# Both layer-norm normalisations moved from the Vector engine to the Scalar engine, with the per-row factors prepared on GpSimd

A Trainium2 kernel in raw Bass, reviewed for correctness before it was run.

## The reference

~~~python
import numpy as np
import jax
import jax.numpy as jnp
def _softmax(x, axis=-1):
    return jax.nn.softmax(x, axis=axis)
def _gelu(x):
    return jax.nn.gelu(x, approximate=True)
def _silu(x):
    return jax.nn.silu(x)
def _sigmoid(x):
    return jax.nn.sigmoid(x)
def _layernorm(x, axis=-1, eps=1e-05):
    m = jnp.mean(x, axis=axis, keepdims=True)
    v = jnp.var(x, axis=axis, keepdims=True)
    return (x - m) / jnp.sqrt(v + eps)
def _scatter_add(tgt, idx, src, axis=0):
    return tgt.at[idx].add(src)
def _segment_sum(src, seg, n):
    return jax.ops.segment_sum(src, seg, n)
kernel_name = 'mk_seq_preln_d1_jaxref_r4_1eb070'
def setup_inputs(seed: int=0):
    np.random.seed(seed)
    _w = jnp.asarray
    def _L0_attn_setup():
        import jax, jax.numpy as jnp
        import numpy as np
        import math
        B, N, E, D = (4, 2048, 256, 64)
        key = jax.random.key(seed)
        kx, kq, kk, kv, ko = jax.random.split(key, 5)
        x = jax.random.normal(kx, (B, N, E), dtype=jnp.float32)
        wq = jnp.sign(jax.random.normal(kq, (D, E), dtype=jnp.float32)) / math.sqrt(E)
        wk = jnp.sign(jax.random.normal(kk, (D, E), dtype=jnp.float32)) / math.sqrt(E)
        wv = jnp.sign(jax.random.normal(kv, (D, E), dtype=jnp.float32)) / math.sqrt(E)
        wo = jnp.sign(jax.random.normal(ko, (E, D), dtype=jnp.float32)) / math.sqrt(D)
        return {'x': x, 'wq': wq, 'wk': wk, 'wv': wv, 'wo': wo}
    _L0_attn_in = _L0_attn_setup()
    def _L0_ffn_setup():
        import jax, jax.numpy as jnp
        import numpy as np
        from jax import lax
        H = 256
        E = 8
        E_MLP = E - 4
        TOP_K = 2
        I = 128
        KC = 4
        SHARED_SCALE = 1.0
        key = jax.random.key(seed)
        ks = jax.random.split(key, 8)
        B, S = (4, 1024)
        s_h = 1.0 / np.sqrt(H)
        s_i = 1.0 / np.sqrt(I)
        return {'hidden_states': jax.random.normal(ks[0], (B, S, H), dtype=jnp.float32), 'Wr': jax.random.normal(ks[1], (H, E), dtype=jnp.float32) * s_h, 'router_bias': jnp.zeros((E,), dtype=jnp.float32), 'Wg': jax.random.normal(ks[2], (E_MLP, H, I), dtype=jnp.float32) * s_h, 'Wu': jax.random.normal(ks[3], (E_MLP, H, I), dtype=jnp.float32) * s_h, 'Wd': jax.random.normal(ks[4], (E_MLP, I, H), dtype=jnp.float32) * s_i, 'conv_w': jax.random.normal(ks[5], (KC, 1, H), dtype=jnp.float32) * (1.0 / np.sqrt(KC)), 'conv_b': jnp.zeros((H,), dtype=jnp.float32)}
    _L0_ffn_in = _L0_ffn_setup()
    _d = {'L0_attn_x': _L0_attn_in['x'], 'L0_attn_wq': _L0_attn_in['wq'], 'L0_attn_wk': _L0_attn_in['wk'], 'L0_attn_wv': _L0_attn_in['wv'], 'L0_attn_wo': _L0_attn_in['wo'], 'L0_ffn_Wr': _L0_ffn_in['Wr'], 'L0_ffn_router_bias': _L0_ffn_in['router_bias'], 'L0_ffn_Wg': _L0_ffn_in['Wg'], 'L0_ffn_Wu': _L0_ffn_in['Wu'], 'L0_ffn_Wd': _L0_ffn_in['Wd'], 'L0_ffn_conv_w': _L0_ffn_in['conv_w'], 'L0_ffn_conv_b': _L0_ffn_in['conv_b']}
    _x0 = _d['L0_attn_x']
    _d['L0_attn_x'] = jax.random.normal(jax.random.fold_in(jax.random.key(seed), 1), (8, 2048, 256), dtype=_x0.dtype)
    del _x0
    return _d
def reference(L0_attn_x, L0_attn_wq, L0_attn_wk, L0_attn_wv, L0_attn_wo, L0_ffn_Wr, L0_ffn_router_bias, L0_ffn_Wg, L0_ffn_Wu, L0_ffn_Wd, L0_ffn_conv_w, L0_ffn_conv_b):
    def _L0_attn_ref(x, wq, wk, wv, wo):
        import jax, jax.numpy as jnp
        import numpy as np
        import math
        B, N, E, D = (4, 2048, 256, 64)
        Q = jnp.einsum('bne,de->bnd', x, wq)
        K = jnp.einsum('bne,de->bnd', x, wk)
        V = jnp.einsum('bne,de->bnd', x, wv)
        energy = jnp.einsum('bnd,bne->bde', K, V)
        context = jnp.einsum('bnd,bde->bne', Q, energy)
        context = context * jnp.asarray(math.sqrt(3.0 / D), dtype=context.dtype)
        out = jnp.einsum('bnd,ed->bne', context, wo)
        return out
    def _L0_ffn_ref(hidden_states, Wr, router_bias, Wg, Wu, Wd, conv_w, conv_b):
        import jax, jax.numpy as jnp
        import numpy as np
        from jax import lax
        H = 256
        E = 8
        E_MLP = E - 4
        TOP_K = 2
        I = 128
        KC = 4
        SHARED_SCALE = 1.0
        B, S, Hd = hidden_states.shape
        T = B * S
        x = hidden_states.reshape(T, Hd)
        scores = jax.nn.sigmoid(x @ Wr)
        _, idx = lax.top_k(scores + router_bias, TOP_K)
        w = jnp.take_along_axis(scores, idx, axis=-1)
        w = w / (jnp.sum(w, axis=-1, keepdims=True) + 1e-09)
        cw = jnp.zeros((T, E), dtype=x.dtype).at[jnp.arange(T)[:, None], idx].add(w)
        g = jnp.einsum('th,ehi->tei', x, Wg)
        u = jnp.einsum('th,ehi->tei', x, Wu)
        hid = jax.nn.silu(g) * u
        mlp_out = jnp.einsum('tei,eih->teh', hid, Wd)
        routed = jnp.einsum('te,teh->th', cw[:, :E_MLP], mlp_out)
        routed = routed + cw[:, E_MLP:E_MLP + 1] * x
        routed = routed + cw[:, E_MLP + 2:E_MLP + 3] * x
        routed = routed + cw[:, E_MLP + 3:E_MLP + 4] * jax.nn.relu(x)
        routed = routed.reshape(B, S, Hd)
        shared = lax.conv_general_dilated(hidden_states, conv_w, window_strides=(1,), padding=[(KC - 1, 0)], dimension_numbers=('NHC', 'HIO', 'NHC'), feature_group_count=Hd) + conv_b
        return routed + SHARED_SCALE * shared
    x = L0_attn_x
    x = x + _L0_attn_ref(_layernorm(x, axis=-1), L0_attn_wq, L0_attn_wk, L0_attn_wv, L0_attn_wo)
    x = x + _L0_ffn_ref(_layernorm(x, axis=-1), L0_ffn_Wr, L0_ffn_router_bias, L0_ffn_Wg, L0_ffn_Wu, L0_ffn_Wd, L0_ffn_conv_w, L0_ffn_conv_b)
    return x
_drawn_inputs = setup_inputs
def setup_inputs(seed=0):
    import zlib
    import numpy as np
    out = dict(_drawn_inputs(seed))
    spreads = {'L0_ffn_router_bias': (0.0, 0.8), 'L0_ffn_conv_b': (0.0, 0.8)}
    factors = {'L0_ffn_Wr': 8.0,
     'L0_ffn_Wg': 8.0,
     'L0_ffn_Wu': 8.0,
     'L0_ffn_Wd': 8.0,
     'L0_ffn_conv_w': 8.0}
    for name, (base, spread) in spreads.items():
        noise = np.random.default_rng([zlib.crc32(name.encode()), seed]).standard_normal(out[name].shape)
        drawn = base * np.exp(spread * noise) if base else spread * noise
        out[name] = jnp.asarray(drawn.astype(out[name].dtype))
    for name, factor in factors.items():
        out[name] = (out[name] * factor).astype(out[name].dtype)
    return out
~~~

## The kernel before

This version passed the check below.

Parts that the change does not touch are left out, as marked.

~~~python
import math
from contextlib import ExitStack
import concourse.bass as bass
from concourse import mybir
F32 = mybir.dt.float32
F32R = mybir.dt.float32r
U32 = mybir.dt.uint32
ALU = mybir.AluOpType
ACT = mybir.ActivationFunctionType
AXX = mybir.AxisListType.X
P = 128
LAG = {"L": 0, "A": 1, "X": 4, "B": 5, "R": 6, "C": 7, "Y": 8}
UNROLL = 4
EPS_LN = 1e-5
EPS_W = 1e-9
class Step:
    def __init__(self, r, s, groups):
        self.r, self.s, self.groups = r, s, groups
        self.peeled = isinstance(r, int)
    def on(self, stage):
        return not self.peeled or 0 <= UNROLL * self.r + self.s - LAG[stage] < self.groups
    def was_on(self, stage):
        return not self.peeled or 0 <= UNROLL * self.r + self.s - 1 - LAG[stage] < self.groups
    def later(self, stage, n):
        return not self.peeled or UNROLL * self.r + self.s - LAG[stage] >= n
    def first(self, stage):
# ... lines 27 to 46 left out
    def chain(self):
        return self.first("B") and self.on("B")
GU_BANK = [k % 3 for k in range(8)]
def program(nc, x, wq, wkT, wvT, woT, wr, rbias, wg, wu, wd, convwb, cw_rows, out):
    T, H = x.shape
    D = wq.shape[0]
    NE = wr.shape[1]
    EM, _, I = wg.shape
    KC = convwb.shape[1] - 1
    HC = H // P
    TG = 4
    GT = TG * P
    NG = T // GT
    SCALE = math.sqrt(3.0 / D)
    assert D == 64 and I == P and HC == 2 and NG % UNROLL == 0
    ROUNDS = (NG + max(LAG.values())) // UNROLL
    LOOP = (LAG["Y"] // UNROLL, NG // UNROLL)
# ... lines 64 to 66 left out
    with ctx:
        def sb(name, shape, dt=F32):
            return ctx.enter_context(nc.sbuf_tensor(name, shape, dt))
        def bank(name):
            return ctx.enter_context(nc.psum_tensor(name, [P, 512], F32))
        def sem(name):
            return ctx.enter_context(nc.semaphore(name))
        wq_sb = sb("wq_sb", [D, H])
        wkT_sb = sb("wkT_sb", [P, HC, D])
        wvT_sb = sb("wvT_sb", [P, HC, D])
        woT_sb = sb("woT_sb", [D, H])
        wr_sb = sb("wr_sb", [P, HC, NE])
        wgu_hi = sb("wgu_hi", [P, 2, EM, HC, I], F32R)
        wgu_lo = sb("wgu_lo", [P, 2, EM, HC, I], F32R)
        wd_hi = sb("wd_hi", [P, EM, H], F32R)
        wd_lo = sb("wd_lo", [P, EM, H], F32R)
        conv_w = sb("conv_w", [P, HC, KC + 1])
        bias8 = sb("bias8", [P, NE])
        ident = sb("ident", [P, P])
        ident_r = sb("ident_r", [P, P], F32R)
        iota_u = sb("iota_u", [P, NE], U32)
        iota_f = sb("iota_f", [P, NE])
        tick = sb("tick", [1, 1])
        eps_ln = sb("eps_ln", [P, TG])
        half_neg = sb("half_neg", [P, TG])
        inv_e = sb("inv_e", [P, TG * NE])
        xa = sb("xa", [P, 2, TG, H])
        stats1 = sb("stats1", [P, TG, 6])
        mv1 = sb("mv1", [P, TG, 2])
        rstd1 = sb("rstd1", [P, TG])
        xn = sb("xn", [P, TG, H])
        xn_hi = sb("xn_hi", [P, 2, TG, H], F32R)
        xn_lo = sb("xn_lo", [P, 2, TG, H], F32R)
        xnT_hi = sb("xnT_hi", [P, 4, HC, GT], F32R)
        xnT_lo = sb("xnT_lo", [P, 4, HC, GT], F32R)
        gram = sb("gram", [P, HC, H])
        p1 = sb("p1", [P, HC, D])
        et = sb("et", [D, D])
        ff = sb("ff", [D, H])
        m_hi = sb("m_hi", [P, HC, H], F32R)
        m_lo = sb("m_lo", [P, HC, H], F32R)
        acc = sb("acc", [P, 4, TG, H])
        stats2 = sb("stats2", [P, TG, 6])
        mv2 = sb("mv2", [P, TG, 2])
        rstd2 = sb("rstd2", [P, TG])
        x2 = sb("x2", [P, 2, TG, H])
        PAD = KC - 1
        x2T = sb("x2T", [P, 2, HC, PAD + GT])
        x2T_hi = sb("x2T_hi", [P, 2, HC, GT], F32R)
        x2T_lo = sb("x2T_lo", [P, 2, HC, GT], F32R)
        logits = sb("logits", [P, TG * NE])
        enx = sb("enx", [P, TG * NE])
        den = sb("den", [P, TG * NE])
        score = sb("score", [P, TG, NE])
        biased = sb("biased", [P, TG, NE])
        top8 = sb("top8", [P, TG, 8])
        idx8 = sb("idx8", [P, TG, 8], U32)
        idxf = sb("idxf", [P, TG, 2])
        hot = sb("hot", [P, 2, TG, NE])
        chosen = sb("chosen", [P, TG, NE])
        raw = sb("raw", [P, TG, NE])
        wsum = sb("wsum", [P, TG])
        wsum_eps = sb("wsum_eps", [P, TG])
# ... lines 130 to 148 left out
        xa_loaded = [sem(f"xa_loaded{k}") for k in range(2)]
        acc_loaded = [sem(f"acc_loaded{k}") for k in range(4)]
        out_stored = [sem(f"out_stored{k}") for k in range(4)]
        cw_stored = sem("cw_stored")
        cwb_loaded = [sem(f"cwb_loaded{k}") for k in range(2)]
        zeroed = sem("zeroed")
        ident_ready = sem("ident_ready")
        identr_ready = sem("identr_ready")
        const_ready = sem("const_ready")
        iota_ready = sem("iota_ready")
        iotaf_ready = sem("iotaf_ready")
        whi_ready = sem("whi_ready")
        wlo_ready = sem("wlo_ready")
        stat1 = sem("stat1")
        aggr1 = sem("aggr1")
        veps1 = sem("veps1")
        rstd1_ready = sem("rstd1_ready")
        xn_ready = sem("xn_ready")
        xnhi_ready = sem("xnhi_ready")
        xnlo_ready = sem("xnlo_ready")
        gram_done = sem("gram_done")
        gram_out = sem("gram_out")
        gramT_done, gramT_out = sem("gramT_done"), sem("gramT_out")
        p1_done, p1_out = sem("p1_done"), sem("p1_out")
        et_done, et_out = sem("et_done"), sem("et_out")
        f_done, f_out = sem("f_done"), sem("f_out")
        m_done, mhi_out, mlo_out = sem("m_done"), sem("mhi_out"), sem("mlo_out")
        xnT_done = sem("xnT_done")
        xnT_out = sem("xnT_out")
        attn_done = sem("attn_done")
        x1_ready = sem("x1_ready")
        stat2 = sem("stat2")
        aggr2 = sem("aggr2")
        veps2 = sem("veps2")
        rstd2_ready = sem("rstd2_ready")
        x2_ready = sem("x2_ready")
        x2T_done = sem("x2T_done")
        x2T_ready = sem("x2T_ready")
        x2Thi_ready = sem("x2Thi_ready")
        x2Tlo_ready = sem("x2Tlo_ready")
        halo_ready = sem("halo_ready")
        router_done = sem("router_done")
        logits_ready = sem("logits_ready")
        enx_ready = sem("enx_ready")
        rt = sem("rt")
        cw_ready = sem("cw_ready")
        cwT_done = sem("cwT_done")
        cwT_ready = sem("cwT_ready")
        gu_done = sem("gu_done")
        gate_ready = sem("gate_ready")
        gatew_ready = sem("gatew_ready")
        hid_ready = sem("hid_ready")
        hidhi_ready = sem("hidhi_ready")
# ... lines 202 to 206 left out
        relu_ready = sem("relu_ready")
        relu_added = sem("relu_added")
        y_done = sem("y_done")
        out_ready = sem("out_ready")
        CT = HC * PAD
        XT = 2 * HC
        N_LOADS = 7 + 2 * EM + 1
        NSPLIT = 3
# ... lines 215 to 226 left out
        def _(sp):
            def load_x(st):
                if st.later("L", 2):
                    sp.wait_ge(xn_ready, st.before("L", TG, -TG))
                sp.dma_start(xa[:, st.slot("L", 2)], x_rows[:, bass.ds(st.group("L") * TG, TG), :])\
                    .then_inc(xa_loaded[st.slot("L", 2)], 16)
            load_x(Step(0, 0, NG))
# ... lines 234 to 245 left out
            def body(st):
                if st.on("L") and not (st.peeled and st.group("L") < 2):
                    load_x(st)
                if st.on("Y"):
                    k = st.slot("Y", 4)
                    for h in range(2):
                        sp.wait_ge(out_ready, st.before("Y", 2, h + 1))
                        sp.dma_start(out_rows[:, bass.ds(st.group("Y") * TG + 2 * h, 2), :],
                                     acc[:, k, 2 * h:2 * h + 2]).then_inc(out_stored[k], 16)
                if st.on("R"):
                    k = st.slot("R", 2)
                    rows = cw_rows[bass.ds(st.group("R"), 1)]
                    sp.wait_ge(cwT_ready, st.before("R", 1, 1))
                    sp.dma_start(rows.rearrange("a e n -> (a e) n"), cwT[:, :]).then_inc(cw_stored, 16)
                    sp.wait_ge(cw_stored, st.before("R", 16, 16))
                    if st.peeled and st.before("R") < 2:
                        sp.wait_ge(whi_ready, NSPLIT)
                        sp.wait_ge(wlo_ready, NSPLIT)
                    sp.dma_start(cwb[:, k].rearrange("p e n -> p (e n)"),
                                 rows.rearrange("a e n -> (a e n)").partition_broadcast(P))\
                        .then_inc(cwb_loaded[k], 16)
                if st.on("X"):
                    k = st.slot("X", 4)
                    if st.later("X", 4):
                        sp.wait_ge(out_stored[k], st.uses("X", 4, 32))
                    sp.dma_start(acc[:, k], x_rows[:, bass.ds(st.group("X") * TG, TG), :])\
                        .then_inc(acc_loaded[k], 16)
            steps(sp, body)
# ... lines 274 to 277 left out
        def _(pe):
# ... lines 279 to 282 left out
            def gate_up(st, k):
# ... lines 284 to 290 left out
                else:
                    ke, kw = divmod((6, 7, 5)[k], 2)
                    if st.later("C", 1):
                        pe.wait_ge((gate_ready, hid_ready)[kw], st.before("C", EM, ke + 1 - EM))
                for c in range(HC):
# ... lines 296 to 298 left out
            def down(st, stage, e):
                pe.wait_ge(hidlo_ready, st.before(stage, EM, e + 1))
                if e == 0 and st.later(stage, 1):
                    pe.wait_ge(out_ready, st.before(stage, 2))
                q = e % 2
                for h in range(2):
                    for k in range(2):
                        tok = slice((2 * h + k) * P, (2 * h + k + 1) * P)
                        last = three(ps_y[h][:, k * H:(k + 1) * H], hid_hi[:, q, tok], hid_lo[:, q, tok],
                                     wd_hi[:, e], wd_lo[:, e], e == 0 and k == 0, False)
                last.then_inc(down_done, 1)
            def conv_add(st):
# ... lines 311 to 320 left out
            def gram_matrix(st):
                pe.wait_ge(xnlo_ready, st.before("A", 1, 1))
                if st.first("A") and st.chain():
                    pe.wait_ge(gram_out, st.chains(2, 2))
                q = st.slot("A", 2)
                for t in range(TG):
                    start = st.first("A") and t == 0
                    stop = st.last("A") and t == TG - 1
                    three(ps_gram[:, 0:H], xn_hi[:, q, t, 0:P], xn_lo[:, q, t, 0:P],
                          xn_hi[:, q, t, :], xn_lo[:, q, t, :], start, stop)
# ... lines 331 to 333 left out
            def xn_transpose(st, part):
                src, q = (xn_hi, xn_lo)[part], st.slot("A", 2)
                for c in range(HC):
                    if part == 1:
                        pe.wait_ge(xnT_out, st.before("A", XT, c + 1))
                    elif c == 1 and st.on("R"):
                        pe.wait_ge(cwT_ready, st.before("R", 1, 1))
                    elif st.on("B"):
                        pe.wait_ge(x1_ready, st.before("B", 2, 2 - c))
                    elif st.later("A", 1):
                        pe.wait_ge(xnT_out, st.before("A", XT, c - 1))
                    for t in range(TG):
# ... lines 346 to 348 left out
            def x2_transpose(st, c):
                if c == 0:
                    pe.wait_ge(x2_ready, st.before("R", TG, TG))
                if st.was_on("A"):
                    pe.wait_ge(xnT_out, st.before("A", XT, c - 1))
# ... lines 354 to 357 left out
                for t in range(TG):
                    last = nc.tensor.transpose(ps_sh[c][:, t * P:(t + 1) * P],
                                               x2[:, st.slot("R", 2), t, c * P:(c + 1) * P], ident[:, :])
                last.then_inc(x2T_done, 1)
            def router(st):
                pe.wait_ge(x2T_ready, st.before("R", HC, HC))
# ... lines 364 to 371 left out
            def attention(st, h):
                if h == 0 and st.chain():
                    pe.wait_ge(mlo_out, st.chains(1, 1))
                elif h == 0:
                    pe.wait_ge(x2Tlo_ready, st.before("R", HC, HC))
                elif st.on("R"):
                    pe.wait_ge(logits_ready, st.before("R", 1, 1))
                else:
# ... lines 380 to 389 left out
            def weights_transpose(st):
                pe.wait_ge(cw_ready, st.before("R", 1, 1))
                if st.on("B"):
                    pe.wait_ge(x1_ready, st.before("B", 2, 1))
                else:
# ... lines 395 to 400 left out
            def chain_gramT(st):
                pe.wait_ge(gram_out, st.chains(2, 2))
                if st.on("R"):
                    pe.wait_ge(x2Tlo_ready, st.before("R", HC, HC))
                else:
# ... lines 406 to 433 left out
            def body(st):
                c_on, y_on, r_on, a_on, b_on, m_on = (st.on("C"), st.on("Y"), st.on("R"), st.on("A"), st.on("B"),
                                                      st.chain())
                if st.peeled and b_on and st.before("B") == 0:
                    pe.wait_ge(w_loaded, 16 * N_LOADS)
                if st.peeled and c_on and st.before("C") == 0:
                    pe.wait_ge(wlo_ready, NSPLIT)
                if r_on:
# ... lines 442 to 472 left out
                if c_on:
                    down(st, "C", 0)
                if b_on:
                    attention(st, 0)
                if c_on:
                    gate_up(st, 5)
                if b_on:
                    attention(st, 1)
                if c_on:
# ... lines 482 to 497 left out
        def _(act):
            def copy(dst, src, scale=1.0):
                return nc.scalar.activation(dst, src, ACT.Copy, scale=scale)
            def silu(st, e):
                act.wait_ge(gu_done, st.before("C", 2 * EM, 2 * e + 1))
                if st.later("C", 1) or e > 1:
                    act.wait_ge(hid_ready, st.before("C", EM, e - 1))
                nc.scalar.activation(gate[:, e % 2], ps_gu[GU_BANK[2 * e]][:, :], ACT.Silu)\
                    .then_inc(gate_ready, 1)
            def hid_high(st, e):
                act.wait_ge(hid_ready, st.before("C", EM, e + 1))
                if st.later("C", 1) or e > 1:
                    act.wait_ge(down_done, st.before("C", EM, e - 1))
                copy(hid_hi[:, e % 2], hid[:, e % 2]).then_inc(hidhi_ready, 1)
            def x2T_out(st, c):
                act.wait_ge(x2T_done, st.before("R", HC, c + 1))
                q = st.slot("R", 2)
                if c == 0:
                    if st.later("R", 2):
                        act.wait_ge(conv_ready, st.before("R", CT, -CT))
                    if st.later("R", 1):
                        act.wait_ge(halo_ready, st.before("R"))
                    if st.later("R", 2):
                        act.wait_ge(gu_done, st.before("R", 2 * EM, -2 * EM))
                copy(x2T[:, q, c, PAD:PAD + GT], ps_sh[c][:, :]).then_inc(x2T_ready, 1)
                copy(x2T_hi[:, q, c], ps_sh[c][:, :]).then_inc(x2Thi_ready, 1)
            def chain_copy(st, done, count, pairs, out_sem, scale=1.0):
                act.wait_ge(done, count)
                for dst, src in pairs:
                    copy(dst, src, scale).then_inc(out_sem, 1)
            act.wait_ge(ident_ready, 1)
            copy(ident_r[:, :], ident[:, :]).then_inc(identr_ready, 1)
            def split_weights():
                act.wait_ge(w_loaded, 16 * N_LOADS)
                copy(wgu_hi[:, 0].rearrange("p e c i -> p (e c i)"), wg_st.rearrange("p e c i -> p (e c i)"))\
                    .then_inc(whi_ready, 1)
                copy(wgu_hi[:, 1].rearrange("p e c i -> p (e c i)"), wu_st.rearrange("p e c i -> p (e c i)"))\
                    .then_inc(whi_ready, 1)
                copy(wd_hi[:, :, :], wd_st).then_inc(whi_ready, 1)
            def xnT_copy(st, part):
                q = st.slot("A", 4)
                for c in range(HC):
                    act.wait_ge(xnT_done, st.before("A", XT, part * HC + c + 1))
                    copy((xnT_hi, xnT_lo)[part][:, q, c], ps_sh[c][:, :]).then_inc(xnT_out, 1)
            def body(st):
                c_on, r_on, m_on, a_on = st.on("C"), st.on("R"), st.chain(), st.on("A")
                if st.peeled and st.r == 0 and st.s == 2:
                    split_weights()
                if m_on:
                    chain_copy(st, gram_done, st.before("A"),
                               [(gram[:, 0, :], ps_gram[:, 0:H]), (gram[:, 1, P:H], ps_gram[:, H:H + P])], gram_out)
                if r_on:
                    x2T_out(st, 0)
                if c_on:
                    silu(st, 0)
                    q = st.slot("C", 2)
                    act.wait_ge(x2T_ready, st.before("C", HC, HC))
                    if st.later("C", 2):
                        act.wait_ge(y_done, st.before("C", 2, -2))
                    for c in range(HC):
                        nc.scalar.activation(conv[:, q, c], x2T[:, q, c, PAD:PAD + GT], ACT.Identity,
                                             bias=conv_w[:, c, KC:KC + 1], scale=conv_w[:, c, PAD:PAD + 1])\
                            .then_inc(tap_ready, 1)
                if r_on:
# ... lines 562 to 571 left out
                if m_on:
                    chain_copy(st, et_done, st.chains(1, 1), [(et[:, :], ps_sh[1][0:D, 0:D])], et_out)
                if c_on:
                    q = st.slot("C", 2)
                    for t in range(TG):
                        act.wait_ge(ident_added, st.before("C", TG, t + 1))
                        nc.scalar.activation(x2[:, q, t], x2[:, q, t], ACT.Relu, scale=cw[:, q, t, EM + 3:EM + 4])\
                            .then_inc(relu_ready, 1)
                if m_on:
                    chain_copy(st, f_done, st.chains(1, 1), [(ff[:, :], ps_sh[1][0:D, 0:H])], f_out, SCALE)
                if c_on:
                    hid_high(st, 1)
                    silu(st, 2)
                if m_on:
                    chain_copy(st, m_done, st.chains(1, 1),
                               [(m_hi[:, :, :], ps_sh[1][:, :].rearrange("p (c n) -> p c n", c=HC))], mhi_out)
                if st.on("L"):
                    act.wait_ge(xn_ready, st.before("L", TG, TG))
                    if st.later("L", 2):
                        act.wait_ge(xnT_done, st.before("L", XT, -XT))
                    copy(xn_hi[:, st.slot("L", 2)], xn[:, :, :]).then_inc(xnhi_ready, 1)
                if c_on:
                    hid_high(st, 2)
                if r_on:
                    act.wait_ge(cwT_done, st.before("R", 1, 1))
                    if st.later("R", 1):
                        act.wait_ge(cw_stored, st.before("R", 16))
                    copy(cwT[:, :], ps_sh[1][0:EM, :]).then_inc(cwT_ready, 1)
                if c_on:
                    silu(st, 3)
                if a_on:
                    xnT_copy(st, 0)
                    xnT_copy(st, 1)
                if c_on:
                    hid_high(st, 3)
            steps(act, body)
        @block.vector
        def _(dve):
            v = nc.vector
            def turn(sem, count):
                dve.wait_ge(sem, count)
                v.tensor_copy(tick[:, :], iota_f[0:1, 0:1])
            def hidden(st, e):
                dve.wait_ge(gatew_ready, st.before("C", EM, e + 1))
                dve.wait_ge(gu_done, st.before("C", 2 * EM, 2 * e + 2))
                if st.later("C", 1) or e > 1:
                    dve.wait_ge(hidlo_ready, st.before("C", EM, e - 1))
                v.tensor_tensor(hid[:, e % 2], ps_gu[GU_BANK[2 * e + 1]][:, :], gate[:, e % 2], ALU.mult)\
                    .then_inc(hid_ready, 1)
            def conv_tap(st, n):
                q, k = st.slot("C", 2), PAD - 1 - n
                for c in range(HC):
                    if n == 0:
                        dve.wait_ge(tap_ready, st.before("C", HC, c + 1))
                    else:
                        dve.wait_ge(conv_ready, st.before("C", CT, HC * (n - 1) + c + 1))
                    v.scalar_tensor_tensor(conv[:, q, c], x2T[:, q, c, k:k + GT], conv_w[:, c, k:k + 1],
                                           conv[:, q, c], ALU.mult, ALU.add).then_inc(conv_ready, 1)
            def norm1_stats(st):
                q = st.slot("L", 2)
                dve.wait_ge(xa_loaded[q], st.uses("L", 2, 16, 16))
                for t in range(TG):
                    v.bn_stats(stats1[:, t], xa[:, q, t]).then_inc(stat1, 1)
                turn(stat1, st.before("L", TG, TG))
                for t in range(TG):
                    v.bn_aggr(mv1[:, t], stats1[:, t]).then_inc(aggr1, 1)
            def norm1(st):
                q = st.slot("L", 2)
                dve.wait_ge(rstd1_ready, st.before("L", 1, 1))
                if st.later("L", 1):
                    dve.wait_ge(xnlo_ready, st.before("L"))
                for t in range(TG):
                    v.tensor_scalar(xn[:, t], xa[:, q, t], mv1[:, t, 0:1], rstd1[:, t:t + 1],
                                    ALU.subtract, ALU.mult).then_inc(xn_ready, 1)
            def residual(st, h):
                q = st.slot("B", 4)
                dve.wait_ge(attn_done, st.before("B", 2, h + 1))
                if h == 0:
                    dve.wait_ge(acc_loaded[q], st.uses("B", 4, 16, 16))
                two = acc[:, q, 2 * h:2 * h + 2].rearrange("p t n -> p (t n)")
                v.tensor_tensor(two, ps_sh[1 - h][:, :], two, ALU.add).then_inc(x1_ready, 1)
            def norm2_stats(st, h):
                q = st.slot("B", 4)
                dve.wait_ge(x1_ready, st.before("B", 2, h + 1))
                for t in (2 * h, 2 * h + 1):
                    v.bn_stats(stats2[:, t], acc[:, q, t]).then_inc(stat2, 1)
                turn(stat2, st.before("B", TG, 2 * h + 2))
                for t in (2 * h, 2 * h + 1):
                    v.bn_aggr(mv2[:, t], stats2[:, t]).then_inc(aggr2, 1)
            def norm2(st):
                q = st.slot("B", 2)
                dve.wait_ge(rstd2_ready, st.before("B", 1, 1))
                if st.later("B", 2):
                    dve.wait_ge(relu_added, st.before("B", 1, -1))
                if st.later("B", 2):
                    dve.wait_ge(x2T_done, st.before("B", HC, -HC))
                for t in range(TG):
                    v.tensor_scalar(x2[:, q, t], acc[:, st.slot("B", 4), t], mv2[:, t, 0:1], rstd2[:, t:t + 1],
                                    ALU.subtract, ALU.mult).then_inc(x2_ready, 1)
            RT = 12 + 2 * TG
            def flat(t):
                return t.rearrange("p t e -> p (t e)")
            def route(st):
                q = st.slot("R", 2)
                issued = [0]
                def after():
                    dve.wait_ge(rt, st.before("R", RT, issued[0]))
                def done(ins):
                    issued[0] += 1
                    ins.then_inc(rt, 1)
                dve.wait_ge(enx_ready, st.before("R", 1, 1))
                done(v.tensor_scalar(den[:, :], enx[:, :], 1.0, None, ALU.add))
                after()
                done(v.reciprocal(flat(score[:, :, :]), den[:, :]))
                after()
                done(v.tensor_tensor(biased[:, :, :], score[:, :, :],
# ... lines 688 to 702 left out
                after()
                done(v.tensor_tensor(raw[:, :, :], chosen[:, :, :], score[:, :, :], ALU.mult))
                after()
                done(v.tensor_reduce(wsum[:, :], raw[:, :, :], AXX, ALU.add))
# ... lines 707 to 710 left out
                after()
                if st.later("R", 2):
                    dve.wait_ge(relu_ready, st.before("R", TG, -TG))
                if st.later("R", 2):
                    dve.wait_ge(cwT_done, st.before("R", 1, -1))
                v.tensor_tensor(cw[:, q], raw[:, :, :], winv[:, :].unsqueeze(2).broadcast_to([P, TG, NE]),
                                ALU.mult).then_inc(cw_ready, 1)
                dve.wait_ge(cw_ready, st.before("R", 1, 1))
                done(v.tensor_tensor(coef[:, q], cw[:, q, :, EM], cw[:, q, :, EM + 2], ALU.add))
                assert issued[0] == RT
            def x2T_low(st, c):
                q = st.slot("R", 2)
                dve.wait_ge(x2Thi_ready, st.before("R", HC, c + 1))
                v.tensor_tensor(x2T_lo[:, q, c], ps_sh[c][:, :], x2T_hi[:, q, c].bitcast(F32), ALU.subtract)\
                    .then_inc(x2Tlo_ready, 1)
            def split_weights():
                dve.wait_ge(w_loaded, 16 * N_LOADS)
                dve.wait_ge(whi_ready, NSPLIT)
                for hi, lo, full in ((wgu_hi[:, 0].rearrange("p e c i -> p (e c i)"),
# ... lines 730 to 734 left out
                                     (wd_hi[:, :, :], wd_lo[:, :, :], wd_st)):
                    v.tensor_tensor(lo, full, hi.bitcast(F32), ALU.subtract).then_inc(wlo_ready, 1)
            dve.wait_ge(iota_ready, 1)
            v.tensor_copy(iota_f[:, :], iota_u[:, :]).then_inc(iotaf_ready, 1)
            dve.wait_ge(iotaf_ready, 1)
            def output(st, h):
                k = st.slot("Y", 4)
                dve.wait_ge(y_done, st.before("Y", 2, h + 1))
                dve.wait_ge(relu_added, st.before("Y", 1, 1))
                two = acc[:, k, 2 * h:2 * h + 2].rearrange("p t n -> p (t n)")
                v.tensor_tensor(two, ps_y[h][:, :], two, ALU.add).then_inc(out_ready, 1)
            def body(st):
                c_on, y_on, r_on, b_on, m_on = st.on("C"), st.on("Y"), st.on("R"), st.on("B"), st.chain()
                if st.peeled and st.r == 0 and st.s == 3:
                    split_weights()
                if c_on:
                    q = st.slot("C", 2)
                    dve.wait_ge(rt, st.before("C", RT, RT))
                    for t in range(TG):
                        a = acc[:, st.slot("C", 4), t]
                        v.scalar_tensor_tensor(a, x2[:, q, t], coef[:, q, t:t + 1], a, ALU.mult, ALU.add)\
                            .then_inc(ident_added, 1)
                if r_on:
                    q = st.slot("R", 2)
                    if st.later("R", 1):
                        dve.wait_ge(x2T_ready, st.before("R", HC))
                    if st.later("R", 2):
                        dve.wait_ge(conv_ready, st.before("R", CT, -CT))
                    if st.first("R"):
# ... lines 764 to 772 left out
                if c_on:
                    hidden(st, 0)
                    conv_tap(st, 1)
                if r_on:
                    dve.wait_ge(router_done, st.before("R", 1, 1))
                    v.tensor_copy(logits[:, :], ps_sh[0][:, 0:TG * NE]).then_inc(logits_ready, 1)
                if st.on("L"):
                    norm1_stats(st)
                if y_on:
                    output(st, 0)
                    output(st, 1)
                if c_on:
                    hidden(st, 1)
                if m_on:
                    dve.wait_ge(mhi_out, st.chains(1, 1))
                    v.tensor_tensor(m_lo[:, :, :], ps_sh[1][:, :].rearrange("p (c n) -> p c n", c=HC),
                                    m_hi[:, :, :].bitcast(F32), ALU.subtract).then_inc(mlo_out, 1)
                if st.on("L"):
                    norm1(st)
                if b_on:
                    residual(st, 0)
                    norm2_stats(st, 0)
                if r_on:
                    route(st)
                if c_on:
                    hidden(st, 2)
                if b_on:
                    residual(st, 1)
                    norm2_stats(st, 1)
                if c_on:
                    conv_tap(st, 2)
                if b_on:
                    norm2(st)
                if c_on:
                    hidden(st, 3)
            steps(dve, body)
        @block.gpsimd
        def _(pool):
            g = nc.gpsimd
            g.memset(ident[:, :], 0.0).then_inc(zeroed, 1)
            pool.wait_ge(zeroed, 1)
            g.affine_select(out=ident[:, :], in_=ident[:, :], compare_op=ALU.not_equal, fill=1.0, base=0,
                            pattern=[[-1, P]], channel_multiplier=1).then_inc(ident_ready, 1)
            g.iota(iota_u[:, :], pattern=[[1, NE]], base=0, channel_multiplier=0).then_inc(iota_ready, 1)
            g.memset(half_neg[:, :], -0.5).then_inc(const_ready, 1)
            g.memset(inv_e[:, :], math.exp(-1.0)).then_inc(const_ready, 1)
            g.memset(eps_ln[:, :], EPS_LN).then_inc(const_ready, 1)
            pool.wait_ge(const_ready, 3)
            def inv_std(mv, out_sb, aggr, aggr_n, veps, veps_n, ready):
                pool.wait_ge(aggr, aggr_n)
                g.tensor_tensor(mv[:, :, 1], mv[:, :, 1], eps_ln[:, :], ALU.add).then_inc(veps, 1)
                pool.wait_ge(veps, veps_n)
                g.tensor_tensor(out_sb[:, :], mv[:, :, 1], half_neg[:, :], ALU.pow).then_inc(ready, 1)
            def gate_weight(st, e):
                q = st.slot("C", 2)
                if e == 0:
                    pool.wait_ge(cwb_loaded[q], st.uses("C", 2, 16, 16))
                pool.wait_ge(gate_ready, st.before("C", EM, e + 1))
                g.tensor_tensor(gate[:, e % 2], gate[:, e % 2], cwb[:, q, e], ALU.mult).then_inc(gatew_ready, 1)
            def hid_low(st, e):
                pool.wait_ge(hidhi_ready, st.before("C", EM, e + 1))
                if st.later("C", 1) or e > 1:
                    pool.wait_ge(down_done, st.before("C", EM, e - 1))
                g.tensor_tensor(hid_lo[:, e % 2], hid[:, e % 2], hid_hi[:, e % 2].bitcast(F32), ALU.subtract)\
                    .then_inc(hidlo_ready, 1)
            def body(st):
                c_on, r_on = st.on("C"), st.on("R")
                if c_on:
                    gate_weight(st, 0)
                    hid_low(st, 0)
                    gate_weight(st, 1)
                if st.on("L"):
                    inv_std(mv1, rstd1, aggr1, st.before("L", TG, TG), veps1, st.before("L", 1, 1), rstd1_ready)
                if r_on:
                    pool.wait_ge(logits_ready, st.before("R", 1, 1))
                    g.tensor_tensor(enx[:, :], inv_e[:, :], logits[:, :], ALU.pow).then_inc(enx_ready, 1)
                if c_on:
                    hid_low(st, 1)
                    gate_weight(st, 2)
                if st.on("L"):
                    pool.wait_ge(xnhi_ready, st.before("L", 1, 1))
                    g.tensor_tensor(xn_lo[:, st.slot("L", 2)], xn[:, :, :], xn_hi[:, st.slot("L", 2)].bitcast(F32),
                                    ALU.subtract).then_inc(xnlo_ready, 1)
                if st.on("B"):
                    inv_std(mv2, rstd2, aggr2, st.before("B", TG, TG), veps2, st.before("B", 1, 1), rstd2_ready)
                if c_on:
                    hid_low(st, 2)
                    gate_weight(st, 3)
                    pool.wait_ge(relu_ready, st.before("C", TG, TG))
                    k = st.slot("C", 4)
                    g.tensor_tensor(acc[:, k], acc[:, k], x2[:, st.slot("C", 2)], ALU.add).then_inc(relu_added, 1)
                    hid_low(st, 3)
            steps(pool, body)
def kernel(**inputs):
    import numpy as np
    import concourse.bacc as bacc
    from concourse.bass_utils import run_bass_kernel_spmd as run
    nc = bacc.Bacc("TRN2", target_bir_lowering=False, num_devices=1)
    a = {k.split("_", 1)[1]: np.asarray(v) for k, v in inputs.items()}
    B, N, H = a["attn_x"].shape
    KC = a["ffn_conv_w"].shape[0]
    EM = a["ffn_Wg"].shape[0]
# ... lines 875 to 888 left out
    for name, v in laid_out.items():
        v = np.ascontiguousarray(v)
        arrays[f"in_{name}"] = v
        args.append(nc.dram_tensor(f"in_{name}", v.shape, mybir.dt.from_np(v.dtype), kind="ExternalInput").ap())
    group = 4 * P
    args.append(nc.dram_tensor("cw_rows", (B * N // group, EM, group), F32, kind="Internal").ap())
    args.append(nc.dram_tensor("out_0", (B * N, H), F32, kind="ExternalOutput").ap())
# ... lines 896 to 899 left out
~~~

## The change

The change takes the two normalising passes off the Vector engine and runs them on the Scalar engine as `Identity` activations with a per-partition scale and bias. GpSimd now computes the negated mean, the reciprocal standard deviation and their product, so each row becomes `x * rstd + shift`. New semaphores `shift1_ready` and `shift2_ready` hand the factors over. Back-waits on `xn_ready`, `x2_ready` and the shift semaphores protect the small statistics buffers when the next group reuses them.

~~~diff
--- before.py
+++ after.py
@@ -87,14 +87,17 @@
         iota_u = sb("iota_u", [P, NE], U32)
         iota_f = sb("iota_f", [P, NE])
         tick = sb("tick", [1, 1])
         eps_ln = sb("eps_ln", [P, TG])
+        zero4 = sb("zero4", [P, TG])
         half_neg = sb("half_neg", [P, TG])
         inv_e = sb("inv_e", [P, TG * NE])
         xa = sb("xa", [P, 2, TG, H])
         stats1 = sb("stats1", [P, TG, 6])
         mv1 = sb("mv1", [P, TG, 2])
+        negm1 = sb("negm1", [P, TG])
         rstd1 = sb("rstd1", [P, TG])
+        shift1 = sb("shift1", [P, TG])
         xn = sb("xn", [P, TG, H])
         xn_hi = sb("xn_hi", [P, 2, TG, H], F32R)
         xn_lo = sb("xn_lo", [P, 2, TG, H], F32R)
         xnT_hi = sb("xnT_hi", [P, 4, HC, GT], F32R)
@@ -107,9 +110,11 @@
         m_lo = sb("m_lo", [P, HC, H], F32R)
         acc = sb("acc", [P, 4, TG, H])
         stats2 = sb("stats2", [P, TG, 6])
         mv2 = sb("mv2", [P, TG, 2])
+        negm2 = sb("negm2", [P, TG])
         rstd2 = sb("rstd2", [P, TG])
+        shift2 = sb("shift2", [P, TG])
         x2 = sb("x2", [P, 2, TG, H])
         PAD = KC - 1
         x2T = sb("x2T", [P, 2, HC, PAD + GT])
         x2T_hi = sb("x2T_hi", [P, 2, HC, GT], F32R)
@@ -162,8 +167,9 @@
         stat1 = sem("stat1")
         aggr1 = sem("aggr1")
         veps1 = sem("veps1")
         rstd1_ready = sem("rstd1_ready")
+        shift1_ready = sem("shift1_ready")
         xn_ready = sem("xn_ready")
         xnhi_ready = sem("xnhi_ready")
         xnlo_ready = sem("xnlo_ready")
         gram_done = sem("gram_done")
@@ -180,8 +186,9 @@
         stat2 = sem("stat2")
         aggr2 = sem("aggr2")
         veps2 = sem("veps2")
         rstd2_ready = sem("rstd2_ready")
+        shift2_ready = sem("shift2_ready")
         x2_ready = sem("x2_ready")
         x2T_done = sem("x2T_done")
         x2T_ready = sem("x2T_ready")
         x2Thi_ready = sem("x2Thi_ready")
@@ -533,8 +540,26 @@
                     .then_inc(whi_ready, 1)
                 copy(wgu_hi[:, 1].rearrange("p e c i -> p (e c i)"), wu_st.rearrange("p e c i -> p (e c i)"))\
                     .then_inc(whi_ready, 1)
                 copy(wd_hi[:, :, :], wd_st).then_inc(whi_ready, 1)
+            def norm1(st):
+                q = st.slot("L", 2)
+                act.wait_ge(shift1_ready, st.before("L", 1, 1))
+                if st.later("L", 1):
+                    act.wait_ge(xnlo_ready, st.before("L"))
+                for t in range(TG):
+                    nc.scalar.activation(xn[:, t], xa[:, q, t], ACT.Identity, bias=shift1[:, t:t + 1],
+                                         scale=rstd1[:, t:t + 1]).then_inc(xn_ready, 1)
+            def norm2(st):
+                q = st.slot("B", 2)
+                act.wait_ge(shift2_ready, st.before("B", 1, 1))
+                if st.later("B", 2):
+                    act.wait_ge(relu_added, st.before("B", 1, -1))
+                if st.later("B", 2):
+                    act.wait_ge(x2T_done, st.before("B", HC, -HC))
+                for t in range(TG):
+                    nc.scalar.activation(x2[:, q, t], acc[:, st.slot("B", 4), t], ACT.Identity,
+                                         bias=shift2[:, t:t + 1], scale=rstd2[:, t:t + 1]).then_inc(x2_ready, 1)
             def xnT_copy(st, part):
                 q = st.slot("A", 4)
                 for c in range(HC):
                     act.wait_ge(xnT_done, st.before("A", XT, part * HC + c + 1))
@@ -585,8 +610,9 @@
                 if m_on:
                     chain_copy(st, m_done, st.chains(1, 1),
                                [(m_hi[:, :, :], ps_sh[1][:, :].rearrange("p (c n) -> p c n", c=HC))], mhi_out)
                 if st.on("L"):
+                    norm1(st)
                     act.wait_ge(xn_ready, st.before("L", TG, TG))
                     if st.later("L", 2):
                         act.wait_ge(xnT_done, st.before("L", XT, -XT))
                     copy(xn_hi[:, st.slot("L", 2)], xn[:, :, :]).then_inc(xnhi_ready, 1)
@@ -598,8 +624,10 @@
                         act.wait_ge(cw_stored, st.before("R", 16))
                     copy(cwT[:, :], ps_sh[1][0:EM, :]).then_inc(cwT_ready, 1)
                 if c_on:
                     silu(st, 3)
+                if st.on("B"):
+                    norm2(st)
                 if a_on:
                     xnT_copy(st, 0)
                     xnT_copy(st, 1)
                 if c_on:
@@ -631,19 +659,13 @@
                 q = st.slot("L", 2)
                 dve.wait_ge(xa_loaded[q], st.uses("L", 2, 16, 16))
                 for t in range(TG):
                     v.bn_stats(stats1[:, t], xa[:, q, t]).then_inc(stat1, 1)
+                if st.later("L", 1):
+                    dve.wait_ge(shift1_ready, st.before("L"))
                 turn(stat1, st.before("L", TG, TG))
                 for t in range(TG):
                     v.bn_aggr(mv1[:, t], stats1[:, t]).then_inc(aggr1, 1)
-            def norm1(st):
-                q = st.slot("L", 2)
-                dve.wait_ge(rstd1_ready, st.before("L", 1, 1))
-                if st.later("L", 1):
-                    dve.wait_ge(xnlo_ready, st.before("L"))
-                for t in range(TG):
-                    v.tensor_scalar(xn[:, t], xa[:, q, t], mv1[:, t, 0:1], rstd1[:, t:t + 1],
-                                    ALU.subtract, ALU.mult).then_inc(xn_ready, 1)
             def residual(st, h):
                 q = st.slot("B", 4)
                 dve.wait_ge(attn_done, st.before("B", 2, h + 1))
                 if h == 0:
@@ -654,21 +676,13 @@
                 q = st.slot("B", 4)
                 dve.wait_ge(x1_ready, st.before("B", 2, h + 1))
                 for t in (2 * h, 2 * h + 1):
                     v.bn_stats(stats2[:, t], acc[:, q, t]).then_inc(stat2, 1)
+                if h == 0 and st.later("B", 1):
+                    dve.wait_ge(shift2_ready, st.before("B"))
                 turn(stat2, st.before("B", TG, 2 * h + 2))
                 for t in (2 * h, 2 * h + 1):
                     v.bn_aggr(mv2[:, t], stats2[:, t]).then_inc(aggr2, 1)
-            def norm2(st):
-                q = st.slot("B", 2)
-                dve.wait_ge(rstd2_ready, st.before("B", 1, 1))
-                if st.later("B", 2):
-                    dve.wait_ge(relu_added, st.before("B", 1, -1))
-                if st.later("B", 2):
-                    dve.wait_ge(x2T_done, st.before("B", HC, -HC))
-                for t in range(TG):
-                    v.tensor_scalar(x2[:, q, t], acc[:, st.slot("B", 4), t], mv2[:, t, 0:1], rstd2[:, t:t + 1],
-                                    ALU.subtract, ALU.mult).then_inc(x2_ready, 1)
             RT = 12 + 2 * TG
             def flat(t):
                 return t.rearrange("p t e -> p (t e)")
             def route(st):
@@ -786,10 +800,8 @@
                 if m_on:
                     dve.wait_ge(mhi_out, st.chains(1, 1))
                     v.tensor_tensor(m_lo[:, :, :], ps_sh[1][:, :].rearrange("p (c n) -> p c n", c=HC),
                                     m_hi[:, :, :].bitcast(F32), ALU.subtract).then_inc(mlo_out, 1)
-                if st.on("L"):
-                    norm1(st)
                 if b_on:
                     residual(st, 0)
                     norm2_stats(st, 0)
                 if r_on:
@@ -800,10 +812,8 @@
                     residual(st, 1)
                     norm2_stats(st, 1)
                 if c_on:
                     conv_tap(st, 2)
-                if b_on:
-                    norm2(st)
                 if c_on:
                     hidden(st, 3)
             steps(dve, body)
         @block.gpsimd
@@ -816,14 +826,18 @@
             g.iota(iota_u[:, :], pattern=[[1, NE]], base=0, channel_multiplier=0).then_inc(iota_ready, 1)
             g.memset(half_neg[:, :], -0.5).then_inc(const_ready, 1)
             g.memset(inv_e[:, :], math.exp(-1.0)).then_inc(const_ready, 1)
             g.memset(eps_ln[:, :], EPS_LN).then_inc(const_ready, 1)
-            pool.wait_ge(const_ready, 3)
-            def inv_std(mv, out_sb, aggr, aggr_n, veps, veps_n, ready):
+            g.memset(zero4[:, :], 0.0).then_inc(const_ready, 1)
+            pool.wait_ge(const_ready, 4)
+            def norm_factors(mv, negm, rstd, shift, aggr, aggr_n, veps, veps_n, rstd_ready, rstd_n, ready):
                 pool.wait_ge(aggr, aggr_n)
                 g.tensor_tensor(mv[:, :, 1], mv[:, :, 1], eps_ln[:, :], ALU.add).then_inc(veps, 1)
+                g.tensor_tensor(negm[:, :], zero4[:, :], mv[:, :, 0], ALU.subtract).then_inc(veps, 1)
                 pool.wait_ge(veps, veps_n)
-                g.tensor_tensor(out_sb[:, :], mv[:, :, 1], half_neg[:, :], ALU.pow).then_inc(ready, 1)
+                g.tensor_tensor(rstd[:, :], mv[:, :, 1], half_neg[:, :], ALU.pow).then_inc(rstd_ready, 1)
+                pool.wait_ge(rstd_ready, rstd_n)
+                g.tensor_tensor(shift[:, :], negm[:, :], rstd[:, :], ALU.mult).then_inc(ready, 1)
             def gate_weight(st, e):
                 q = st.slot("C", 2)
                 if e == 0:
                     pool.wait_ge(cwb_loaded[q], st.uses("C", 2, 16, 16))
@@ -841,9 +855,12 @@
                     gate_weight(st, 0)
                     hid_low(st, 0)
                     gate_weight(st, 1)
                 if st.on("L"):
-                    inv_std(mv1, rstd1, aggr1, st.before("L", TG, TG), veps1, st.before("L", 1, 1), rstd1_ready)
+                    if st.later("L", 1):
+                        pool.wait_ge(xn_ready, st.before("L", TG))
+                    norm_factors(mv1, negm1, rstd1, shift1, aggr1, st.before("L", TG, TG), veps1,
+                                 st.before("L", 2, 2), rstd1_ready, st.before("L", 1, 1), shift1_ready)
                 if r_on:
                     pool.wait_ge(logits_ready, st.before("R", 1, 1))
                     g.tensor_tensor(enx[:, :], inv_e[:, :], logits[:, :], ALU.pow).then_inc(enx_ready, 1)
                 if c_on:
@@ -853,9 +870,12 @@
                     pool.wait_ge(xnhi_ready, st.before("L", 1, 1))
                     g.tensor_tensor(xn_lo[:, st.slot("L", 2)], xn[:, :, :], xn_hi[:, st.slot("L", 2)].bitcast(F32),
                                     ALU.subtract).then_inc(xnlo_ready, 1)
                 if st.on("B"):
-                    inv_std(mv2, rstd2, aggr2, st.before("B", TG, TG), veps2, st.before("B", 1, 1), rstd2_ready)
+                    if st.later("B", 1):
+                        pool.wait_ge(x2_ready, st.before("B", TG))
+                    norm_factors(mv2, negm2, rstd2, shift2, aggr2, st.before("B", TG, TG), veps2,
+                                 st.before("B", 2, 2), rstd2_ready, st.before("B", 1, 1), shift2_ready)
                 if c_on:
                     hid_low(st, 2)
                     gate_weight(st, 3)
                     pool.wait_ge(relu_ready, st.before("C", TG, TG))
~~~

## The check

The check is the build for the chip, then a run in the instruction-level simulator with its race detector on. The run must end, and the outputs must be finite and agree with the reference within bounds. The ways it can end:

A. it passes
B. a data race: two accesses to the same memory (SBUF, PSUM or DRAM) that nothing orders, a PSUM bank conflict among them
C. a semaphore race: a wait that different increments can meet, or an increment or clear that is not ordered with a wait and can change what the wait sees
D. deadlock or hang: instructions wait on each other for ever, whether the build finds the cycle, the simulator stops, or the run times out
E. NaN or inf turns up in an output or on the way
F. wrong values: finite, but they differ from the reference by more than the check allows
G. a read of memory that was never written or still holds another tile's data, or an access out of bounds
H. the build refuses the kernel: no space, an operand or instruction that the hardware rules do not allow, or a check of the builder such as low-precision accumulation
I. the chip stops the program with an error

## The review, before the run

**Least trusted: `stats1` reuse on the Vector engine.** `norm1_stats` issues `v.bn_stats(stats1[:, t], xa[:, q, t])`, waits for `stat1`, then `v.bn_aggr(mv1[:, t], stats1[:, t])`. `stats1` has one slot.

Before the change, the Vector `norm1` waited for `rstd1_ready`. GpSimd raises that only after waiting for `aggr1`, so the next group's `bn_stats` came after the finished `bn_aggr`. That wait has left the engine. Its replacement, `dve.wait_ge(shift1_ready, st.before("L"))`, stands after the four `bn_stats`. It covers `mv1`, not `stats1`.

Does another wait close it?
- Steps 7 and later: `hidden(2)` waits for `gatew_ready`, which follows `norm_factors` in GpSimd order. Closed.
- Step 6 to 7: `route` waits for `enx_ready`, also after `norm_factors`. Closed.
- Step 5 to 6: `router_done` depends on `x2_ready`, raised by Scalar after its `norm1`. Closed.
- Steps 1 to 5: B starts at step 5 and R at step 6, so before `norm1_stats` the Vector engine waits only for `xa_loaded[q]`, plus weight waits at step 3. The load of group g waits for `xn_ready` of group g-2, and `whi_ready` at step 3 reaches back only to group 1. Nothing shows that `bn_aggr` of group g-1 has finished.

So for groups 1 to 5, `bn_stats` overwrites `stats1` while the previous group's `bn_aggr` read is ordered by queue position alone. In-order issue probably makes this harmless on silicon. This kernel nevertheless orders same-engine pairs by semaphore elsewhere. The halo write waits for `conv_ready`, although both the taps and the halo are Vector work. The Trainium skill (VectorE: DVE Perf Modes) says the drain is no visibility fence for a same-engine read-after-write. Whether the detector accepts a bare write-after-read is the open question.

**`stats2`.** The late wait has the same shape, but R is on in the step after every B. `router_done` through `x2_ready`, `shift2_ready` and `aggr2` orders it. Safe.

**`mv`, `negm`, `rstd`, `shift`.** `bn_aggr` waits for the previous shift. GpSimd waits for the previous `xn_ready` or `x2_ready` before rewriting factors. `veps` rises by two per group and is waited at `before(.., 2, 2)`. `const_ready` rises four times and is waited at 4. `rstd` is awaited before the product. Safe.

**`xa`, `xn`.** Scalar sees the load through `aggr1` and `shift1_ready`. SP reloads after `xn_ready`, which also follows the `bn_stats` reads. `xn` is rewritten after `xnlo_ready`, itself after `xnhi_ready`. The high-part copy waits for `xn_ready`. Safe.

**`acc`, `x2`.** Scalar reads `acc` at step g+5. Vector rewrites it at g+7, after the router chain that starts from `x2_ready`. `norm2` keeps the old waits for `relu_added` and `x2T_done`. Safe.

**Deadlock.** Scalar `norm2` needs `relu_added` of group g-2 in the same step. GpSimd reaches it after `hid_low(2)` and `gate_weight(3)`, which need Scalar's `hid_high(2)` and `silu(3)`, both earlier in Scalar order. `shift2` needs `attention(1)`. PE issues that before `xn_transpose(0)`, whose c=0 waits for two `x1_ready`. `xnT_copy` therefore gains no circular prerequisite. `norm1` needs only GpSimd's second block. No cycle found.

**PSUM banks.** The new activations touch only SBUF, and the `ps_sh` hand-offs keep their waits.

**Space, legality.** Five new 16-byte rows per partition and two semaphores. `Identity` with pointer bias and scale is already used for the convolution.

**Numerics, initialisation.** `zero4` is set before use. The mean is small against the deviation, so `x*rstd + shift` loses only rounding. A top-2 flip on a near tie is unlikely.

Chances: A 0.42, B 0.46, C 0.02, D 0.03, E 0.01, F 0.03, G 0.01, H 0.02, I 0.00.

Forecast: B.

## The result

The version failed with a data race.

~~~text
RaceCondition: Single-core race (core 0)
WRITE(stats1) without proper synchronization with prior op READ(stats1) which is DVE instruction #7, but this WRITE is only synchronized with DVE instructions through #5.
Prior Instruction I-4286 : DVE BNStatsAggregate out=[dt.float32@mv1_set:[[8, 128], [1, 2]]] in=[dt.float32@stats1_set:[[24, 128], [1, 6]]]  update:S[aggr1]++1
Current Instruction I-4291 : DVE BNStats wait:S[xa_loaded1]>=16 out=[dt.float32@stats1_set:[[24, 128], [1, 6]]] in=[dt.float32@xa_set+1024:[[2048, 128], [1, 256]]]  update:S[stat1]++1
~~~

## The repair

A later version passed the same check. Against the failing version:

~~~diff
--- before.py
+++ after.py
@@ -652,39 +652,39 @@
                     if n == 0:
                         dve.wait_ge(tap_ready, st.before("C", HC, c + 1))
                     else:
                         dve.wait_ge(conv_ready, st.before("C", CT, HC * (n - 1) + c + 1))
                     v.scalar_tensor_tensor(conv[:, q, c], x2T[:, q, c, k:k + GT], conv_w[:, c, k:k + 1],
                                            conv[:, q, c], ALU.mult, ALU.add).then_inc(conv_ready, 1)
             def norm1_stats(st):
                 q = st.slot("L", 2)
                 dve.wait_ge(xa_loaded[q], st.uses("L", 2, 16, 16))
+                if st.later("L", 1):
+                    dve.wait_ge(shift1_ready, st.before("L"))
                 for t in range(TG):
                     v.bn_stats(stats1[:, t], xa[:, q, t]).then_inc(stat1, 1)
-                if st.later("L", 1):
-                    dve.wait_ge(shift1_ready, st.before("L"))
                 turn(stat1, st.before("L", TG, TG))
                 for t in range(TG):
                     v.bn_aggr(mv1[:, t], stats1[:, t]).then_inc(aggr1, 1)
             def residual(st, h):
                 q = st.slot("B", 4)
                 dve.wait_ge(attn_done, st.before("B", 2, h + 1))
                 if h == 0:
                     dve.wait_ge(acc_loaded[q], st.uses("B", 4, 16, 16))
                 two = acc[:, q, 2 * h:2 * h + 2].rearrange("p t n -> p (t n)")
                 v.tensor_tensor(two, ps_sh[1 - h][:, :], two, ALU.add).then_inc(x1_ready, 1)
             def norm2_stats(st, h):
                 q = st.slot("B", 4)
                 dve.wait_ge(x1_ready, st.before("B", 2, h + 1))
+                if h == 0 and st.later("B", 1):
+                    dve.wait_ge(shift2_ready, st.before("B"))
                 for t in (2 * h, 2 * h + 1):
                     v.bn_stats(stats2[:, t], acc[:, q, t]).then_inc(stat2, 1)
-                if h == 0 and st.later("B", 1):
-                    dve.wait_ge(shift2_ready, st.before("B"))
                 turn(stat2, st.before("B", TG, 2 * h + 2))
                 for t in (2 * h, 2 * h + 1):
                     v.bn_aggr(mv2[:, t], stats2[:, t]).then_inc(aggr2, 1)
             RT = 12 + 2 * TG
             def flat(t):
                 return t.rearrange("p t e -> p (t e)")
             def route(st):
                 q = st.slot("R", 2)
                 issued = [0]
~~~

## Which parts matter

Each of these was run through the same check:

- only the part of the repair at lines 661 to 664 (from `for t in range(TG):`) of the failing version: passed the check
- only the part of the repair at lines 678 to 681 (from `for t in (2 * h, 2 * h + 1):`) of the failing version: failed with a data race, as before

## Why

**The fault.** `stats1` has one slot, `stats1 = sb("stats1", [P, TG, 6])`. Each group writes it with four `v.bn_stats(stats1[:, t], xa[:, q, t])` and reads it with four `v.bn_aggr(mv1[:, t], stats1[:, t])`, all on the Vector engine. The next group's `bn_stats` must come after the previous group's `bn_aggr`.

In the passing version that order came from Vector's own `norm1`, which waited with `dve.wait_ge(rstd1_ready, st.before("L", 1, 1))`. GpSimd raises `rstd1_ready` only after `pool.wait_ge(aggr, aggr_n)`, so the wait also proved that the four `bn_aggr` had finished. Moving `norm1` to the Scalar engine took that wait off Vector. The replacement, `dve.wait_ge(shift1_ready, st.before("L"))`, stands after the four `bn_stats`. It protects `mv1` but comes too late for `stats1`.

**The message, counted.** The Vector instructions, from the printed code, are:
- #1, the `iota_f` copy.
- #2 to #5, group 0's `bn_stats`.
- #6, the `tick` copy in `turn`.
- #7 to #10, group 0's `bn_aggr`.

Instruction #7 therefore reads `stats1[:, 0]`, and the tool's prior operand has no offset, which agrees. "through #5" is what `turn(stat1, 4)` proved, the last `bn_stats`.

The current instruction reads `xa_set+1024`. That is slot 1, token tile 0, since one slot holds 4 × 256 elements. It waits for `xa_loaded1` at 16, the first load of that slot, so it is group 1's first `bn_stats`. That load has no `xn_ready` wait, because `st.later("L", 2)` is false for group 1. The load semaphore thus says nothing about group 0's `bn_aggr`. Vector has issued that read earlier, but no wait shows it finished.

**The repair.** The part at lines 661 to 664 moves the `shift1_ready` wait above the `bn_stats` loop. For group g it waits for `shift1_ready` to reach g. GpSimd raises the g-th only after `aggr1` reached 4g, so every earlier `bn_aggr` has completed. The wait still precedes this group's `bn_aggr`, so `mv1` stays protected. This is a real ordering and not a way to hide the report. The run with this part alone passed.

The part at lines 678 to 681 does the same for `stats2`. Alone it failed as before, and the other part passed without it, so it has nothing to do with this fault. The code agrees. In the step after each B, Vector waits for `router_done` before `norm2_stats`. That chain runs back through `x2T_ready`, `x2T_done`, `x2_ready` and `shift2_ready` to `aggr2`.

**Not settled.** The tool names only the pair of groups 0 and 1. That groups 2 to 5 are exposed as well follows from the code by the review's argument; it is not run as a separate case.

## On a chip

Harm on a chip is not shown. The skill's PSUM page says the Vector queue is strict FIFO, and in the code at least three other Vector instructions lie between each `bn_aggr` read and the `bn_stats` that overwrites the same row, so a real overwrite looks unlikely. The VectorE page's measured warning is about a same-engine read after a write; nothing shown measures a write after a read, so the code has no proven order here.

## The review in hindsight

The review was right and named the exact buffer, pair and early groups. The deciding step was to ask which other duties the removed Vector `norm1` wait had performed, and then to see that its replacement "stands after the four `bn_stats`. It covers `mv1`, not `stats1`." It then walked the steps to find where another wait closed the gap, and found none for "groups 1 to 5". Its first exposed group, 1, is the one in the message.

It also cleared `stats2` through `router_done`, and the run with only the `stats1` part of the repair bears this out: it passed with the `stats2` wait still late.

It left A at 0.42 because it called it an "open question" whether the detector accepts a bare same-engine write after a read. Its own evidence leaned further. The printed Vector body already waits with `dve.wait_ge(conv_ready, st.before("R", CT, -CT))`, which the review read as ordering Vector's halo write after Vector's taps. A passing kernel that pays for such waits suggests that program order alone is not enough.

## What to carry to other kernels

When work moves from one engine to another, list every buffer the old engine's wait was ordering, including those the moved instruction never touched. A wait that let an engine read one result may also have been the only proof that its own earlier reads had finished. Place the replacement wait before the first instruction that overwrites any of those buffers, and check the early trips where later stages are not yet running. In this check a write after a read on the same engine needed a wait or an explicit drain: queue order alone was refused.
